# A change to a kernel

A Trainium2 kernel in raw Bass. Each change is traced through the code before it is run; then its result is given, and at the end why.

## The inputs

From the reference program:

~~~python
kernel_name = 'mk_seq_postln_d1_jaxref_r4_0ec9a3'
~~~

The reference program's inputs, by name, type and shape:

~~~text
L0_attn_hidden_states: float32 [4, 1024, 512]
L0_attn_Wq: float32 [512, 512]
L0_attn_Wk: float32 [512, 512]
L0_attn_Wv: float32 [512, 512]
L0_attn_Wo: float32 [512, 512]
L0_attn_learnable_bias: float32 [32, 256]
L0_attn_softmax_offset: float32 [32]
L0_ffn_weight: float32 [512, 512]
L0_ffn_bias: float32 [512]
~~~

## The kernel

This version passes the check below. Parts that the changes do not touch are left out, as marked.

~~~python
from contextlib import ExitStack
import numpy as np
import concourse.bass as bass
from concourse import mybir
FP32 = mybir.dt.float32
FP32R = mybir.dt.float32r
BF16 = mybir.dt.bfloat16
I32 = mybir.dt.int32
ALU = mybir.AluOpType
ACT = mybir.ActivationFunctionType
AX = mybir.AxisListType
P = 128
B, S, DM = 4, 1024, 512
H, D = 32, 16
# ... lines 15 to 18 left out
HG = 4
G = H // HG
TOK = B * S
NK = DM // P
CH = 512
NCH = S // CH
NB = S // P
BAND = 3 * P
EXT = 512
PARTS = 3
STACK = 6 * D
ROWS = STACK + PARTS
VW = 2 * D
VS = D + 1
NEG = -1.0e30
LOWEST = -3.0e38
EPS = 1.0e-5
QBLK = 32
# ... lines 37 to 55 stand in the diff
    for I in range(NB):
        end = P * (I + 1)
        if end <= CH:
            out.append((I, 0, end))
        else:
            cut = min(end - BAND, CH)
            out += [(I, 0, cut), (I, cut, end)]
    return out
MAX_UNITS = max_units()
# ... lines 65 to 76 stand in the diff
PAIRS = B * 8
BESIDE_0 = 12
PLACES = 6
FIRST_ORDER = [(0, k) for k in range(NM)] + [(1, k) for k in range(4)] + [(0, "M")] + [(1, k) for k in range(4, NM)]
# ... lines 81 to 83 left out
def beside(pair, place):
    slot = (pair - BESIDE_0) * PLACES + place
    slots = (PAIRS - BESIDE_0) * PLACES
    found = [m for m in range(2 * NM) if m * slots // (2 * NM) == slot] if slot >= 0 else []
    assert len(found) < 2
    return found[0] if found else None
def part_turn(pair):
    def buf(pair):
# ... lines 92 to 100 stand in the diff
    return [sum(v_turn(x)[0] == i for x in range(pair)) for i in range(2)]
def ring_order(first, last):
    order = []
    for b in range(B):
        more = not (last and b >= B - AHEAD)
        for u in range(NU):
            if more:
                order += [(b, k) for ks in units_beside(u) for k in ks]
            if u == MT_LEFT and not (last and b > B - AHEAD):
                order.append((b - 1, "M"))
            if not (first and b == 0) and u == OT_LEFT:
                order.append((b - 1, "O1"))
# ... lines 113 to 119 left out
FIRST_GROUP, MIDDLE, LAST_GROUP = range(3)
# ... lines 121 to 136 left out
        self.before = FIRST_USES[n, k]
# ... lines 138 to 141 left out
FIRST = 8
# ... lines 143 to 154 left out
def build(nc, hT, h, wqT, wkT, wvT, woT, bias, bias_rev, offset, wff, bff, cos, sin, out):
    ctx = ExitStack()
    with ctx:
# ... lines 158 to 172 left out
        q_stack = sb("q_stack", [P, 4, HG, S], BF16)
        k_stack = sb("k_stack", [P, 4, HG, S], BF16)
        probs = sb("probs", [P, 3, HG, CH])
        v_sb = sb("v_sb", [P, 2, NB, HG * VW])
        bias_q = sb("bias_q", [P, HG, BAND])
        bias_s = sb("bias_s", [P, 2, 2, BAND])
# ... lines 179 to 182 left out
        bias_r = (bias_r0, bias_r1)
# ... lines 184 to 188 left out
        ident_r = sb("ident_r", [P, P], FP32R)
# ... lines 190 to 206 left out
        hT_in = [stack[:, 3, :, :].rearrange("p a t -> p (a t)").bitcast(FP32)[:, 3 * CH:4 * CH]
                 for stack in (q_stack, k_stack)] + [work[:, 3, :], hT_in3[:, :]]
        rope_cos = [rope_tables[:, 0, :], rope_tables[:, 1, :]]
        rope_sin = [o_sb[:, 0, :], o_sb[:, 1, :]]
        arena = probs[:, :, :, :].rearrange("p a b t -> p (a b) t")
        rot = [(arena[:, 0:2, :], arena[:, 8:10, :])[x % 2] for x in range(PAIRS - 2)] + \
            [attn[:, 0:2, :], attn[:, 16:18, :]]
        raw = [(arena[:, 2:4, :], arena[:, 4:6, :], arena[:, 6:8, :])[x % 3] for x in range(PAIRS - 2)] + \
            [attn[:, 2:4, :], attn[:, 18:20, :]]
        rest = arena[:, 10:12, :]
# ... lines 217 to 225 stand in the diff
        ps_o = ps[:, 7, :]
        st3 = [q_stack[:, i, :, :].rearrange("p a t -> p (a t)").bitcast(FP32) for i in range(4)] + \
              [k_stack[:, i, :, :].rearrange("p a t -> p (a t)").bitcast(FP32) for i in range(4)]
        def wide(i, half):
# ... lines 230 to 266 left out
        zero = sb("zero", [P, 2])
# ... lines 268 to 276 left out
        ones_set = sem("ones_set")
# ... lines 278 to 289 left out
        hT_lo = sem("hT_lo")
# ... lines 291 to 293 left out
        raw_read_dve = sem("raw_read_dve")
        sin_ready = sem("sin_ready")
        rot_ready = sem("rot_ready")
        rot_hi = sem("rot_hi")
        rest_ready = sem("rest_ready")
        rot_mid = sem("rot_mid")
        rot_lo = sem("rot_lo")
        parts_stored = [sem(f"parts_stored{i}") for i in range(4)]
        v_ready = sem("v_ready")
        v_stored = [sem(f"v_stored{i}") for i in range(2)]
# ... lines 304 to 309 left out
        seeded = sem("seeded")
# ... lines 311 to 357 left out
        def _(sp):
# ... lines 359 to 365 left out
            def load_rope(c, r):
                for table, src in ((rope_cos, cos), (rope_sin, sin)):
                    sp.dma_start(table[r], src[:, r, c * CH:(c + 1) * CH]).then_inc(rope_loaded[r], 16)
# ... lines 369 to 384 left out
            def load_stack(g, b, buf):
                def rows(scr, s0, ns):
                    return scr[s0:s0 + ns, :, bass.ds(g * HG, HG), b * S:(b + 1) * S]\
                        .rearrange("s d h t -> (s d) h t")
                for r, s in enumerate(Q_PART):
                    sp.dma_start(q_stack[D * r:D * (r + 1), buf, :, :], rows(q_parts, s, 1))\
                        .then_inc(stack_loaded[buf], 16)
                for r, ns in K_DMAS:
# ... lines 393 to 399 stand in the diff
                return bass.AP(tensor=vectors.tensor, offset=head * EXT,
                               ap=[[1, P], [EXT, heads], [1, BAND]])
            def load_bias_q(g, hl):
                sp.dma_start(bias_q[:, hl:hl + 1, :], skewed(ext_q_dram, g * HG + hl, 1))\
                    .then_inc(bias_q_loaded[hl], 16)
            def load_bias_k(g):
                sp.dma_start(bias_in, skewed(ext_k_dram, g * HG, HG)).then_inc(bias_in_loaded, 16)
            def load_shift(n, buf):
                wait_then_address(shift_split, n + 1)
                for s in range(PARTS):
                    sp.dma_start(q_stack[STACK + s:STACK + s + 1, buf, :, :]
                                 .rearrange("p h (i t) -> p (h i) t", t=P),
                                 shift_parts[:, s, :]).then_inc(shift_loaded[buf], 16)
            def store_parts(done):
                b, c, q = done // 8, done // 4 % 2, done % 4
                dst = (q_parts, k_parts)[q // 2]
                buf = part_turn(done)[0]
                wait_then_address(rot_lo, done + 1)
                for s in range(PARTS):
                    for a in range(2):
                        row = a * HALF + (q % 2) * 4
                        sp.dma_start(
                            dst[s, row:row + 4, :, b * S + c * CH:b * S + (c + 1) * CH]
                            .rearrange("d h t -> (d h) t"),
                            part_bufs[buf][:, s, a, :]).then_inc(parts_stored[buf], 16)
            def wait_parts(pairs):
                for i in range(4):
# ... lines 427 to 433 stand in the diff
                    sp.wait_ge(ext_stored, 16 * 2)
# ... lines 435 to 469 stand in the diff
            store_parts(PAIRS - 1)
            wait_parts(PAIRS)
            for i in range(2):
                sp.wait_ge(v_stored[i], FIRST + 16 * v_uses(PAIRS)[i])
            load_shift(1, 1)
            def phase2(g, kind):
                last = kind == LAST_GROUP
                for b in range(B):
                    n = g * B + b
                    more = not (last and b >= B - AHEAD)
# ... lines 480 to 490 left out
                    if not (last and b == B - 1):
                        wait_then_address(pv_done, FIRST + n * NT)
                        gv, bv = ahead(g, b, 1)
                        load_v(gv, bv, bv % 2)
                    if b == 1 and not last:
                        for hl in range(HG):
                            wait_then_address(ring_read, Use(g, b, (hl + 1) * NMU - 1, kind).before + 1)
# ... lines 498 to 508 left out
            def iteration(at):
                if at(3).exists and at(5).exists:
                    wait_then_address(y_read, FIRST + W3 * (at(3).s + 1))
# ... lines 512 to 521 left out
        def _(pe):
# ... lines 523 to 526 left out
            def maxima(g, b, ks, use_of):
                for k in ks:
                    I, c0, c1 = MAX_UNITS[k % NMU]
                    hl = k // NMU
                    if k == 0:
                        pe.wait_ge(stack_loaded[b], 16 * 9 * (g + 1))
                    use = use_of(k)
                    wait_use(use)
# ... lines 535 to 575 stand in the diff
                wait_use(use)
                for i in range(4):
                    mm = pe.transpose(ps_ring[:, use.bank, i * P:(i + 1) * P],
                                      o_sb[:, c, i * P:(i + 1) * P], ident[:, :])
                mm.then_inc(ring_filled, 1)
            def transpose_shift(n, use):
                pe.wait_ge(shift_steps, 4 * n + 2)
                wait_use(use)
                pe.transpose(ps_ring[0:HG * NB, use.bank, 0:P], shift[:, :], ident[:, :]).then_inc(ring_filled, 1)
            def transpose_weight(kt, use):
                pe.wait_ge(wq_steps, 24)
                wait_use(use)
                for nt in range(NK):
                    mm = pe.transpose(ps_ring[:, use.bank, :].bitcast(BF16)[:, nt * P:(nt + 1) * P],
                                      wq_nat[:, nt, kt * P:(kt + 1) * P], ident16[:, :])
                mm.then_inc(ring_filled, 1)
# ... lines 592 to 600 left out
            def products(chunk, i, kt):
                tile = chunk * 12 + i
                w = 2 if i % 3 == 2 else i // 6
                for first, second in ((0, 0), (0, 1), (1, 0)):
# ... lines 605 to 611 left out
                    mm = pe.matmul(ps[:, RING + tile % PBANKS, :], lhsT, rhs, start=(kt == 0 and first + second == 0),
                                   stop=(kt == NK - 1 and first == 1))
                return mm
            def begin(tile):
                if tile >= PBANKS:
# ... lines 617 to 619 left out
                    else:
                        pe.wait_ge(raw_ready, FIRST + old // 3 + 1)
                        pe.wait_ge(raw_read_dve, FIRST + old // 3 + 1)
            for chunk in range(2 * B):
                for kt in range(NK):
# ... lines 625 to 627 left out
                    for i in range(2):
                        if kt == 0:
                            begin(12 * chunk + i)
                        mm = products(chunk, i, kt)
# ... lines 632 to 634 left out
                for i in range(2, 9):
# ... lines 636 to 638 left out
                    for kt in range(NK):
                        if chunk == 0 and i in (2, 6):
                            pe.wait_ge(w_lo[w], kt + 1)
                        mm = products(chunk, i, kt)
# ... lines 643 to 647 left out
                for kt in range(NK):
                    for i in range(9, 12):
                        if kt == 0:
                            begin(12 * chunk + i)
                        mm = products(chunk, i, kt)
# ... lines 653 to 667 left out
            def phase2(g, kind):
                last = kind == LAST_GROUP
# ... lines 670 to 701 left out
            def transpose_attn(s, par):
                pe.wait_ge(at_evac, FIRST + s)
                for w in range(W3):
                    for kt in range(NK):
                        mm = pe.transpose(ps_at[:, w, kt * P:(kt + 1) * P],
                                          attn[:, s * W3 + w, kt * P:(kt + 1) * P], ident[:, :])
                mm.then_inc(at_t, 1)
            def out_projection(s, par, w):
# ... lines 710 to 713 left out
                for kt in range(NK):
                    mm = pe.matmul(ps_y[t % 3], at_T[par][:, w, kt * P:(kt + 1) * P], wo_sb[:, kt, :],
                                   start=(kt == 0), stop=(kt == NK - 1))
                mm.then_inc(y_done, 1)
            def transpose_quantised(s, par):
                pe.wait_ge(a_ready, FIRST + s + 1)
                pe.wait_ge(a_evac, FIRST + s)
                for w in range(W3):
                    for kt in range(NK):
                        mm = pe.transpose(ps_a[:, w, kt * P:(kt + 1) * P], aq[par][:, w, kt * P:(kt + 1) * P],
                                          ident16[:, :])
                mm.then_inc(a_t, 1)
            def linear(s, par):
                pe.wait_ge(a_evac, FIRST + s + 1)
                pe.wait_ge(z_read, FIRST + s)
                for w in range(W3):
                    pe.matmul(ps_z[:, w, :], ones_bf, bff_parts, start=True, stop=False)
                    for kt in range(NK):
                        mm = pe.matmul(ps_z[:, w, :], aq_T[par][:, w, kt * P:(kt + 1) * P], wq_T[:, kt, :],
                                       start=False, stop=(kt == NK - 1))
                mm.then_inc(z_done, 1)
# ... lines 735 to 749 left out
        def _(act):
            start_counters(act, [raw_ready, v_ready, exp_done, o_copied, at_evac, a_evac, out_ready])
            def take_up(n):
# ... lines 753 to 755 left out
                if n >= 3:
                    act.wait_ge(rot_ready, FIRST + 2 * (n - 2))
                if bank < 7:
                    act.activation(raw[n], ps[:, bank:bank + 2, :], ACT.Copy).then_inc(raw_ready, 1)
                else:
                    act.activation(raw[n][:, 0, :], ps[:, 7, :], ACT.Copy)
                    act.activation(raw[n][:, 1, :], ps[:, RING, :], ACT.Copy).then_inc(raw_ready, 1)
            def take_values(n):
# ... lines 764 to 770 stand in the diff
                buf, turn = part_turn(n)
                act.wait_ge(rot_ready, FIRST + 2 * n + 2)
                act.wait_ge(parts_stored[buf], FIRST + 96 * turn)
                act.activation(part_bufs[buf][:, 0, :, :], rot[n], ACT.Copy).then_inc(rot_hi, 1)
# ... lines 775 to 781 stand in the diff
                elif kt == 0:
                    act.wait_ge(w_loaded[NK if w == 2 else NK + 1], 16)
                act.activation(w_r[:, 0, w, kt, :], w_in[{0: 0, 2: 1, 1: 2}[w]][:, kt, :], ACT.Copy,
                               scale=1.0 if w else SCALE).then_inc(w_hi[w], 1)
            def operand_hi(chunk, kt):
                act.wait_ge(hT_loaded[kt], 16 * (chunk + 1))
                if chunk and kt < NK - 1:
                    act.wait_ge(hT_left, (NK - 1) * (chunk - 1) + kt + 1)
                elif chunk:
                    act.wait_ge(proj_done, 12 * chunk)
                act.activation(hT_r[:, 0, kt, :], hT_in[kt], ACT.Copy).then_inc(hT_hi, 1)
            for kt in range(NK):
                weight_hi(0, kt)
                operand_hi(0, kt)
# ... lines 796 to 801 stand in the diff
                    operand_hi(done // 4 + 1, 3)
                take_up(done)
                if done:
                    second_part(done - 1)
                take_values(done)
                if done % 4 == 2 and more:
                    operand_hi(done // 4 + 1, 0)
                if done < PAIRS - 1:
                    first_part(done)
                if done % 4 == 2 and more:
# ... lines 812 to 837 stand in the diff
                        seed(g, u // 2 + 1, n * NU + u + 1)
                elif u % 2 and more:
                    seed(*more, 0, n * NU + u + 1)
            def copy_out(n, c, done):
                act.wait_ge(pv_done, FIRST + n * NT + done)
                act.activation(o_sb[:, c, :], ps_o, ACT.Copy).then_inc(o_copied, 1)
# ... lines 844 to 847 left out
            act.wait_ge(raw_read_dve, FIRST + 32)
            seed(0, 0)
            def phase2(g, kind):
                last = kind == LAST_GROUP
                for b in range(B):
                    n = g * B + b
                    for u in range(NU):
# ... lines 855 to 866 stand in the diff
                            copy_out(n, 0, T_OF_CHUNK[0])
                    if not (last and b >= B - AHEAD):
                        exp_off(n + 2, (b + 2) % B)
                    if last and b == B - 1:
                        copy_out(n, 1, NT)
            groups(act, phase2)
            def copy_attn_T(s, par):
                act.wait_ge(at_t, s + 1)
                act.activation(at_T[par], ps_at, ACT.Copy).then_inc(at_evac, 1)
            def copy_quantised_T(s, par):
                act.wait_ge(a_t, s + 1)
                act.activation(aq_T[par], ps_a, ACT.Copy).then_inc(a_evac, 1)
            def root(which, s, par, stats_done, done):
                act.wait_ge(stats_done, s * 6 + 4)
                act.activation(std[:, which, par, :], mv[:, which, par, :, 1], ACT.Sqrt,
                               bias=eps[:, :]).then_inc(done, 1)
            def normalise(which, s, par, stats_done, dst, src, done):
                act.wait_ge(stats_done, s * 6 + 6)
                for w in range(W3):
                    act.activation(dst[:, w, :], src[:, w, :], ACT.Identity,
                                   bias=nmr[:, which, par, w:w + 1], scale=rstd[:, which, par, w:w + 1])\
                        .then_inc(done, 1)
# ... lines 889 to 910 left out
            act.wait_ge(pv_done, FIRST + 32 * NT)
            iterations3(iteration)
        @block.gpsimd
        def _(pool):
            start_counters(pool, [sin_ready, a_ready])
# ... lines 916 to 920 left out
            pool.wait_ge(ident_set, 1)
            pool.affine_select(out=ident[:, :], in_=ident[:, :], compare_op=ALU.not_equal, fill=1.0,
                               base=0, pattern=[[-1, P]], channel_multiplier=1).then_inc(ident_ready, 1)
# ... lines 924 to 933 stand in the diff
            pool.tensor_copy(ident_r[:, :], ident[:, :]).then_inc(ident_ready, 1)
            def turn_by_sine(b, pair):
                c, q = pair // 4, pair % 4
# ... lines 937 to 939 left out
                pool.tensor_tensor(turned, turned, rope_sin[q % 2].unsqueeze(1).broadcast_to([P, 2, CH]),
                                   ALU.mult).then_inc(sin_ready, 1)
            def operand_lo(chunk, kt):
                pool.wait_ge(hT_hi, NK * chunk + kt + 1)
                pool.tensor_tensor(hT_r[:, 1, kt, :], hT_in[kt], hT_r[:, 0, kt, :].bitcast(FP32),
                                   ALU.subtract).then_inc(hT_lo, 1)
            def take_bias(g, par):
                pool.wait_ge(bias_in_loaded, 16 * (g + 1))
                hi, lo = bias_r[par][:, 0, :, :], bias_r[par][:, 1, :, :]
                pool.tensor_copy(hi, bias_in[:, 0:2, ::-1]).then_inc(bias_split, 1)
                pool.wait_ge(bias_split, 3 * g + 1)
                pool.tensor_tensor(lo, bias_in[:, 0:2, ::-1], hi.bitcast(FP32), ALU.subtract)\
                    .then_inc(bias_split, 1)
                pool.tensor_copy(bias_s[:, par, :, :], bias_in[:, 2:HG, ::-1])\
# ... lines 954 to 959 stand in the diff
                    chunk = 2 * b + pair // 4 + 1
                    if pair % 4 == 2 and chunk < 2 * B:
                        for kt in range(NK):
                            operand_lo(chunk, kt)
                    if pair == 0 and b >= 2:
                        pool.wait_ge(sin_ready, FIRST + 8 * b + 1)
                    if (b, pair) == (2, 0):
                        take_bias(0, 0)
                        pool.wait_ge(bias_split, 3)
                    if (b, pair) == (3, 0):
                        for i in (0, 2):
# ... lines 971 to 976 stand in the diff
            pool.memset(k_stack[STACK:ROWS, 3, :, :], 1.0).then_inc(ones_set, 1)
            pool.wait_ge(ones_set, 5)
            for g in range(1, G):
# ... lines 980 to 984 left out
            pool.wait_ge(pv_done, FIRST + 32 * NT)
            def scale_q(s, par):
                pool.wait_ge(x2_ready, 2 * (s + 1))
                pool.wait_ge(q_steps, s * 5 + 5)
                pool.tensor_tensor(qs[par].rearrange("p w (q e) -> p (w q) e", e=QBLK),
                                   x2[s % 4].rearrange("p w (q e) -> p (w q) e", e=QBLK),
                                   qinv[:, par * 2 * NQ:(par + 1) * 2 * NQ].unsqueeze(2)
                                   .broadcast_to([P, 2 * NQ, QBLK]), ALU.mult).then_inc(q_scaled, 1)
                pool.wait_ge(q_scaled, 2 * s + 1)
                pool.tensor_scalar(qs[par], qs[par], 6.0, -6.0, ALU.min, ALU.max).then_inc(q_scaled, 1)
            def unscale_q(s, par):
                pool.wait_ge(round_steps, s * 4 + 4)
                pool.tensor_tensor(aq[par].rearrange("p w (q e) -> p (w q) e", e=QBLK),
                                   rounded.rearrange("p w (q e) -> p (w q) e", e=QBLK),
                                   qscale[:, par * 2 * NQ:(par + 1) * 2 * NQ].unsqueeze(2)
                                   .broadcast_to([P, 2 * NQ, QBLK]), ALU.mult).then_inc(a_ready, 1)
# ... lines 1001 to 1009 left out
        def _(dve):
            start_counters(dve, [raw_read_dve, rot_ready, y_read, z_read])
            for w in (0, 2, 1):
                for kt in range(NK):
                    dve.wait_ge(w_hi[w], kt + 1)
                    dve.scalar_tensor_tensor(w_r[:, 1, w, kt, :], w_in[{0: 0, 2: 1, 1: 2}[w]][:, kt, :],
                                             1.0 if w else SCALE, w_r[:, 0, w, kt, :].bitcast(FP32),
                                             ALU.mult, ALU.subtract).then_inc(w_lo[w], 1)
            def max_unit(g, k, par, use):
                I, c0, c1 = MAX_UNITS[k % NMU]
                hl = k // NMU
                band0 = max(P * (I + 1) - BAND, 0)
                far = min(c1, band0) - c0
                slot = 1 if c0 == 0 else 2
# ... lines 1024 to 1080 left out
            def third_part(pair):
                buf = part_turn(pair)[0]
                dve.wait_ge(rot_mid, pair + 1)
                dve.tensor_tensor(part_bufs[buf][:, 2, :, :], rest, part_bufs[buf][:, 1, :, :],
                                  ALU.subtract).then_inc(rot_lo, 1)
                dve.wait_ge(rot_lo, pair + 1)
            def by_cosine(n):
# ... lines 1088 to 1093 left out
                if bank < 7:
                    dve.tensor_tensor(rot[n], ps[:, bank:bank + 2, :],
                                      cosines.unsqueeze(1).broadcast_to([P, 2, CH]), ALU.mult)\
                        .then_inc(raw_read_dve, 1)
                else:
                    dve.tensor_tensor(rot[n][:, 0, :], ps[:, 7, :], cosines, ALU.mult)
                    dve.tensor_tensor(rot[n][:, 1, :], ps[:, RING, :], cosines, ALU.mult).then_inc(raw_read_dve, 1)
            def rotate(n):
                dve.wait_ge(raw_read_dve, FIRST + n + 1)
                dve.wait_ge(sin_ready, FIRST + n + 1)
                for a, op in ((0, ALU.subtract), (1, ALU.add)):
                    dve.tensor_tensor(rot[n][:, a, :], rot[n][:, a, :], raw[n][:, 1 - a, :],
                                      op).then_inc(rot_ready, 1)
            def take_rest(n):
                dve.wait_ge(rot_ready, FIRST + 2 * n + 2)
                dve.wait_ge(rot_hi, n + 1)
                dve.tensor_tensor(rest, rot[n], part_bufs[part_turn(n)[0]][:, 0, :, :],
                                  ALU.subtract).then_inc(rest_ready, 1)
# ... lines 1112 to 1123 left out
            for n in range(PAIRS):
# ... lines 1125 to 1129 left out
                last = n == PAIRS - 1
                by_cosine(n)
                maximum(n, 4)
                maximum(n, 5)
# ... lines 1134 to 1150 stand in the diff
            def by_block(t):
                return t.rearrange("p w (q e) -> p (w q) e", e=QBLK)
            def per_block(t, par):
                return t[:, par * W3 * NQ:(par + 1) * W3 * NQ]
            def spread(t, par):
                return per_block(t, par).unsqueeze(2).broadcast_to([P, W3 * NQ, QBLK])
# ... lines 1157 to 1225 left out
            def phase2(g, kind):
                last = kind == LAST_GROUP
# ... lines 1228 to 1360 left out
~~~

## The check

Each version is built for the chip and then run in the instruction-level simulator with its race detector on. The run must end, and the outputs must be finite and agree with the reference within bounds. A version can fail by a data race, a semaphore race, a deadlock, NaN or inf, wrong values, a read of memory that it has not written, or a refusal by the build. The simulator fills memory that was never written with NaN and refuses most reads of bytes that still belong to an earlier tile.

## Change 1, to the kernel above

~~~diff
--- before.py
+++ after.py
@@ -37,19 +37,22 @@
 TINY = 2.0 ** -124
 Q_PART = (0, 0, 0, 1, 1, 2)
 K_DMAS = ((0, 3), (3, 2), (5, 1))
-TILES = [(c, J) for c in range(NCH) for J in range(4 * (c + 1))]
+TILES = [(c, js) for c in range(NCH) for js in [[J] for J in range(4 * c + 2)] + [[4 * c + 2, 4 * c + 3]]]
 NT = len(TILES)
 NU = 2 * NT
-T_OF_CHUNK = (4, NT)
-def tile_cols(T):
-    c, J = TILES[T]
-    i0 = max(P * J, CH * c)
-    return c, J, i0, CH * (c + 1) - i0
-def band_cols(T):
-    c, J, i0, w = tile_cols(T)
-    b0 = i0 - P * J
-    return b0, max(0, min(BAND - b0, w))
-BANDED = [T for T in range(NT) if band_cols(T)[1]]
+T_OF_CHUNK = (3, NT)
+def pieces(T):
+    c, js = TILES[T]
+    found, at = [], 0
+    for J in js:
+        i0 = max(P * J, CH * c)
+        w, b0 = CH * (c + 1) - i0, i0 - P * J
+        found.append((J, i0, w, at, b0, max(0, min(BAND - b0, w))))
+        at += w
+    return found
+def width(T):
+    return sum(piece[2] for piece in pieces(T))
+BANDED = [T for T in range(NT) if any(piece[5] for piece in pieces(T))]
 NBAND = len(BANDED)
 def max_units():
     out = []
@@ -65,12 +68,12 @@
 NMU = len(MAX_UNITS)
 NM = HG * NMU
 AHEAD = 2
-SPREAD = 22
+SPREAD = 18
 def units_beside(u):
     ks = list(range(min(NM, NM * u // SPREAD), min(NM, NM * (u + 1) // SPREAD)))
     return ks[:1], ks[1:]
 PV_LEFT, EVAC_LEFT, OT_LEFT = 1, 1, 4
-EVAC_0, OT_0, MT_LEFT = 9, 13, 1
+EVAC_0, OT_0, MT_LEFT = 7, 11, 1
 W_UNITS = (6, 8, 10, 12)
 RING = 3
 PBANKS = 5
@@ -92,9 +95,7 @@
         return pair % 4 if pair < PAIRS - 8 else 1 + 2 * (pair % 2)
     return buf(pair), sum(buf(x) == buf(pair) for x in range(pair))
 def v_turn(pair):
-    def slot(pair):
-        return pair % 2 if pair < PAIRS - 8 else 1
-    return slot(pair), sum(slot(x) == slot(pair) for x in range(pair))
+    return pair % 2, pair // 2
 def parts_uses(pair):
     return [sum(part_turn(x)[0] == i for x in range(pair)) for i in range(4)]
 def v_uses(pair):
@@ -217,9 +218,10 @@
         part_bufs = [stack[:, i, :, :].rearrange("p a t -> p (a t)")[:, 0:PARTS * 2 * CH]
                      .rearrange("p (s a t) -> p s a t", s=PARTS, a=2)
                      for stack in (q_stack, k_stack) for i in (2, 3)]
-        v_kept = v_sb[:, :, :, :].rearrange("p r j w -> p r (j w)")[:, :, 0:NB * HG * VS]
-        v_in = v_kept.rearrange("p r (j w) -> p r j w", j=NB)
-        v_out = v_kept.rearrange("p r (h w) -> p r h w", w=VS)
+        v_flat = v_sb[:, :, :, :].rearrange("p r j w -> p (r j w)")
+        v_places = [v_flat[:, i * NB * HG * VS:(i + 1) * NB * HG * VS] for i in range(3)]
+        v_in = [v_places[i].rearrange("p (j w) -> p j w", j=NB) for i in (0, 2)]
+        v_out = [v_places[i].rearrange("p (h w) -> p h w", w=VS) for i in (1, 2)]
         ps = ctx.enter_context(nc.psum_tensor("ps", [P, 8, CH], FP32))
         ps_ring = ps[:, 0:RING, :]
         ps_s = ps[:, 3:7, :].rearrange("p (r a) t -> p r a t", r=2)
@@ -393,7 +395,7 @@
                     sp.dma_start(k_stack[D * r:D * (r + ns), buf, :, :], rows(k_parts, 0, ns))\
                         .then_inc(stack_loaded[buf], 16)
             def load_v(g, b, buf):
-                sp.dma_start(v_in[:, buf, :, :],
+                sp.dma_start(v_in[buf],
                              v_dram[b * S:(b + 1) * S, bass.ds(g * HG * VS, HG * VS)]
                              .rearrange("(j p) w -> p j w", p=P)).then_inc(v_loaded[buf], 16)
             def skewed(vectors, head, heads):
@@ -427,7 +429,7 @@
                     sp.wait_ge(parts_stored[i], FIRST + 96 * parts_uses(pairs)[i])
             def loads_beside(b, q):
                 if (b, q) == (1, 1):
-                    sp.wait_ge(ones_set, 1)
+                    sp.wait_ge(ones_set, 3)
                     sp.wait_ge(w_lo[1], NK)
                     wait_parts(8)
                     load_stack(0, 0, 0)
@@ -435,35 +437,35 @@
                     for hl in range(HG):
                         load_bias_q(0, hl)
                     load_bias_k(0)
-                if (b, q) == (2, 2):
+                if (b, q) == (2, 1):
                     wait_parts(16)
                     load_stack(0, 1, 1)
-                if (b, q) == (3, 2):
+                if (b, q) == (3, 1):
                     wait_parts(24)
                     load_stack(0, 2, 2)
                 if (b, q) == (3, 4):
-                    sp.wait_ge(v_stored[0], FIRST + 16 * v_uses(24)[0])
-                    sp.wait_ge(v_stored[1], FIRST + 16 * v_uses(8)[1])
+                    for i in range(2):
+                        sp.wait_ge(v_stored[i], FIRST + 16 * v_uses(8)[i])
                     load_v(0, 0, 0)
-                if (b, q) == (3, 1):
+                if (b, q) == (3, 2):
                     load_shift(0, 0)
             for b in range(B):
                 for pair in range(8):
                     c, q = pair // 4, pair % 4
+                    chunk, done = 2 * b + c, 8 * b + pair
+                    if q == 3 and chunk < 2 * B - 1 or q == 0 and chunk:
+                        sp.wait_ge(raw_read_dve, FIRST + done)
+                        sp.wait_ge(sin_ready, FIRST + done)
+                        load_rope((c + 1) % 2 if q == 3 else c, (done - 1) % 2)
                     slot = v_turn(8 * b + pair)[0]
                     wait_then_address(v_ready, FIRST + b * 8 + pair + 1)
                     sp.dma_start(
                         v_dram[b * S + c * CH + q * P:b * S + c * CH + (q + 1) * P, :]
-                        .rearrange("p (h w) -> p h w", w=VS), v_out[:, slot]).then_inc(v_stored[slot], 16)
-                    chunk, done = 2 * b + c, 8 * b + pair
+                        .rearrange("p (h w) -> p h w", w=VS), v_out[slot]).then_inc(v_stored[slot], 16)
                     if q == 1 and chunk < 2 * B - 1:
                         sp.wait_ge(hT_lo, NK * (chunk + 1))
                         for kt in range(NK):
                             load_hT(chunk + 1, kt)
-                    if q == 3 and chunk < 2 * B - 1 or q == 0 and chunk:
-                        sp.wait_ge(raw_read_dve, FIRST + done)
-                        sp.wait_ge(sin_ready, FIRST + done)
-                        load_rope((c + 1) % 2 if q == 3 else c, (done - 1) % 2)
                     if b or pair:
                         store_parts(8 * b + pair - 1)
                     loads_beside(b, pair)
@@ -535,41 +537,43 @@
                     pe.matmul(ps_ring[:, use.bank, 0:c1 - c0], q_stack[0:STACK, b, hl, I * P:(I + 1) * P],
                               k_stack[0:STACK, b, hl, c0:c1], start=True, stop=True).then_inc(ring_filled, 1)
             def scores(g, b, n, u, between):
-                c, J, i0, w = tile_cols(u // 2)
                 if u == 0:
                     if isinstance(n, int) and n == 3:
                         pe.wait_ge(ones_set, 5)
                     pe.wait_ge(shift_loaded[b], 16 * PARTS * (g + 1))
                     pe.wait_ge(bias_split, 3 * (g + 1))
                 pe.wait_ge(exp_done, slot_free(n * NU + u, 2))
-                b0, bw = band_cols(u // 2)
-                in_bank = bw and u % 2
+                in_bank = bool(u // 2 in BANDED and u % 2)
                 if in_bank:
                     pe.wait_ge(seeded, n * NBAND + BANDED.index(u // 2) + 1)
                 for hh in range(2):
                     hl = 2 * (u % 2) + hh
-                    mm = pe.matmul(ps_s[:, u % 2, hh, 0:w], k_stack[0:ROWS, b, hl, J * P:(J + 1) * P],
-                                   q_stack[0:ROWS, b, hl, i0:i0 + w], start=not in_bank,
-                                   stop=bool(in_bank or not bw), skip_group_check=bool(in_bank))
-                    if bw and not in_bank:
-                        for s in range(2):
-                            rhs = bias_r[g % 2][:, s, hl, b0:b0 + bw]
-                            mm = pe.matmul(ps_s[:, u % 2, hh, 0:bw], ident_r[:, :], rhs,
-                                           start=False, stop=(s == 1))
+                    for J, i0, w, at, b0, bw in pieces(u // 2):
+                        mm = pe.matmul(ps_s[:, u % 2, hh, at:at + w], k_stack[0:ROWS, b, hl, J * P:(J + 1) * P],
+                                       q_stack[0:ROWS, b, hl, i0:i0 + w], start=not in_bank,
+                                       stop=in_bank or not bw, skip_group_check=in_bank)
+                        if bw and not in_bank:
+                            for s in range(2):
+                                mm = pe.matmul(ps_s[:, u % 2, hh, at:at + bw], ident_r[:, :],
+                                               bias_r[g % 2][:, s, hl, b0:b0 + bw],
+                                               start=False, stop=(s == 1))
                     if hh == 0:
                         between()
                 mm.then_inc(scored, 1)
             def pv(g, b, n, T):
-                c, J, i0, w = tile_cols(T)
+                c = TILES[T][0]
                 pe.wait_ge(exp_done, FIRST + n * NU + 2 * T + 2)
                 if T == 0:
                     pe.wait_ge(v_loaded[b % 2], 16 * (g * 2 + b // 2 + 1))
-                if J == 0:
+                if T in (0, T_OF_CHUNK[0]):
                     pe.wait_ge(o_copied, FIRST + n * 2 + c)
-                for hl in range(HG):
-                    mm = pe.matmul(ps_o[VW * hl:VW * hl + VS, i0 - CH * c:CH],
-                                   v_in[:, b % 2, J, VS * hl:VS * (hl + 1)], probs[:, T % 3, hl, 0:w],
-                                   start=(J == 0), stop=(T + 1 in T_OF_CHUNK))
+                last_block = TILES[T][1][-1] if T + 1 in T_OF_CHUNK else None
+                for J, i0, w, at, _, _ in pieces(T):
+                    for hl in range(HG):
+                        mm = pe.matmul(ps_o[VW * hl:VW * hl + VS, i0 - CH * c:CH],
+                                       v_in[b % 2][:, J, VS * hl:VS * (hl + 1)],
+                                       probs[:, (n * NT + T) % 3, hl, at:at + w],
+                                       start=(J == 0), stop=(J == last_block))
                 mm.then_inc(pv_done, 1)
             def transpose_out(n, c, use):
                 pe.wait_ge(o_copied, FIRST + n * 2 + c + 1)
@@ -764,7 +768,7 @@
                 act.wait_ge(proj_done, 3 * n + 3)
                 slot, turn = v_turn(n)
                 act.wait_ge(v_stored[slot], FIRST + 16 * turn)
-                act.activation(v_out[:, slot, :, 0:D],
+                act.activation(v_out[slot][:, :, 0:D],
                                ps[:, RING + (3 * n + 2) % PBANKS, :].rearrange("p (h d) -> p h d", d=D), ACT.Copy)\
                     .then_inc(v_ready, 1)
             def first_part(n):
@@ -775,7 +779,6 @@
             def second_part(n):
                 act.wait_ge(rest_ready, n + 1)
                 act.activation(part_bufs[part_turn(n)[0]][:, 1, :, :], rest, ACT.Copy).then_inc(rot_mid, 1)
-            act.wait_ge(ones_set, 3)
             def weight_hi(w, kt):
                 if w == 0:
                     act.wait_ge(w_loaded[kt], 16)
@@ -796,6 +799,7 @@
             for w in (2, 1):
                 for kt in range(NK):
                     weight_hi(w, kt)
+            act.wait_ge(ones_set, 2)
             for done in range(PAIRS):
                 more = done // 4 + 1 < 2 * B
                 if done % 4 == 3 and more:
@@ -812,26 +816,25 @@
                     operand_hi(done // 4 + 1, 1)
                     operand_hi(done // 4 + 1, 2)
             def exp_unit(g, b, n, u):
-                c, J, i0, w = tile_cols(u // 2)
+                w = width(u // 2)
                 act.wait_ge(scored, FIRST + n * NU + u + 1)
                 act.wait_ge(pv_done, slot_free(n * NT + u // 2, 3))
                 if n == 0 and u == 4:
                     act.wait_ge(rot_lo, 32)
                 pr = u % 2
-                act.activation(probs[:, (u // 2) % 3, 2 * pr:2 * pr + 2, 0:w], ps_s[:, pr, :, 0:w],
+                act.activation(probs[:, (n * NT + u // 2) % 3, 2 * pr:2 * pr + 2, 0:w], ps_s[:, pr, :, 0:w],
                                ACT.Exp).then_inc(exp_done, 1)
             def seed(g, T, done=0):
-                c, J, i0, w = tile_cols(T)
-                b0, bw = band_cols(T)
                 if T == 0:
                     act.wait_ge(bias_split, 3 * (g + 1))
                 act.wait_ge(exp_done, FIRST + done)
                 act.sem_inc(act_passed, 1)
-                if w > bw:
-                    act.activation(ps_s[:, 1, :, bw:w], zero[:, :].unsqueeze(2).broadcast_to([P, 2, w - bw]),
-                                   ACT.Copy)
-                act.activation(ps_s[:, 1:2, :, 0:bw], bias_s[:, bass.ds(g % 2, 1), :, b0:b0 + bw], ACT.Copy)\
-                    .then_inc(seeded, 1)
+                for _, _, w, at, b0, bw in pieces(T):
+                    if w > bw:
+                        act.activation(ps_s[:, 1, :, at + bw:at + w],
+                                       zero[:, :].unsqueeze(2).broadcast_to([P, 2, w - bw]), ACT.Copy)
+                    copied = act.activation(ps_s[:, 1, :, at:at + bw], bias_s[:, g % 2, :, b0:b0 + bw], ACT.Copy)
+                copied.then_inc(seeded, 1)
             def seed_after(g, n, u, more):
                 if u % 2 and u + 2 < NU:
                     if u // 2 + 1 in BANDED:
@@ -855,12 +858,12 @@
                         exp_unit(g, b, n, u)
                         if n == 0 and u == 0:
                             first_part(PAIRS - 1)
-                        if n == 0 and u == 2:
-                            second_part(PAIRS - 1)
                         if n == 0 and u == 4:
                             for k in range(AHEAD):
                                 exp_off(k, k)
                         seed_after(g, n, u, (g,) if b < B - 1 else () if last else (g + 1,))
+                        if n == 0 and u == 1:
+                            second_part(PAIRS - 1)
                         if (b or kind != FIRST_GROUP) and u == EVAC_LEFT:
                             copy_out(n - 1, 1, NT)
                         if u == EVAC_0:
@@ -924,10 +927,8 @@
             pool.wait_ge(ident_ready, 1)
             pool.tensor_copy(ident16[:, :], ident[:, :]).then_inc(ident_ready, 1)
             pool.wait_ge(ident_ready, 2)
-            pool.memset(k_stack[STACK:ROWS, 0:2, :, :], 1.0).then_inc(ones_set, 1)
-            pool.wait_ge(ones_set, 1)
             for r in range(2):
-                pool.memset(v_out[:, r, :, D:VS], 1.0).then_inc(ones_set, 1)
+                pool.memset(v_out[r][:, :, D:VS], 1.0).then_inc(ones_set, 1)
             pool.memset(mx[:, :, :, :, :], LOWEST).then_inc(ident_ready, 1)
             pool.memset(eps[:, :], EPS).then_inc(ident_ready, 1)
             pool.memset(zero[:, :], 0.0).then_inc(zero_set, 1)
@@ -954,6 +955,9 @@
                     .then_inc(bias_split, 1)
             for kt in range(NK):
                 operand_lo(0, kt)
+            pool.wait_ge(hT_lo, NK)
+            pool.memset(k_stack[STACK:ROWS, 0:2, :, :], 1.0).then_inc(ones_set, 1)
+            pool.wait_ge(ones_set, 3)
             for b in range(B):
                 for pair in range(8):
                     turn_by_sine(b, pair)
@@ -971,6 +975,12 @@
                             pool.wait_ge(parts_stored[i], FIRST + 96 * parts_uses(24)[i])
                         pool.memset(k_stack[STACK:ROWS, 2, :, :], 1.0).then_inc(ones_set, 1)
                         pool.wait_ge(ones_set, 4)
+            for n in (PAIRS - 2, PAIRS - 1):
+                pool.wait_ge(rot_ready, FIRST + 2 * PAIRS)
+                pool.wait_ge(rot_mid, n + 1)
+                buf = part_turn(n)[0]
+                pool.tensor_tensor(part_bufs[buf][:, 2, :, :], rest, part_bufs[buf][:, 1, :, :],
+                                   ALU.subtract).then_inc(rot_lo, 1)
             pool.wait_ge(sin_ready, FIRST + 32)
             pool.wait_ge(rot_lo, 32)
             pool.wait_ge(parts_stored[3], FIRST + 96 * parts_uses(PAIRS)[3])
@@ -1134,17 +1144,17 @@
                 maximum(n + 1, 0)
                 rotate(n)
                 maximum(n + 1, 1)
-                if n:
+                if n and not last:
                     third_part(n - 1)
                 if last:
                     dve.wait_ge(v_ready, FIRST + 32)
                     seam(0)
+                    dve.wait_ge(rot_lo, PAIRS - 1)
                 maximum(n + 1, 2)
                 take_rest(n)
                 maximum(n + 1, 3)
             for k in range(1, SEAM):
                 seam(k)
-            third_part(PAIRS - 1)
             dve.wait_ge(sin_ready, FIRST + 32)
             MASK = 0x7F800000
             ROUND = 1.5 * 2.0 ** 22
~~~

### Trace

1. The hunks in order:
 - Tile table: `TILES` holds lists of J and `pieces`/`width` replace `tile_cols`/`band_cols`. `T_OF_CHUNK`, `SPREAD`, `EVAC_0` and `OT_0` shrink.
 - `v_turn` alternates always. `v_places` cuts `v_sb` into three.
 - SP: `v_in[buf]`, `ones_set` 3, moved `load_stack`, `load_shift` and `load_rope`, and a new `v_stored` wait.
 - PE: `scores` and `pv` loop over pieces in banks 3-6 and 7. The `probs` slot becomes `(n * NT + T) % 3`.
 - ACT: `v_out[slot]`, the `ones_set` wait moved and lowered to 2, `exp_unit`, `seed`, and an earlier `second_part(31)`.
 - Pool: the `k_stack` ones memset is later, and Pool takes the third parts of pairs 30 and 31.
 - DVE: those two third parts go, and a `rot_lo` 31 wait is added.

2. Table by hand. c=0 gives [0],[1],[2,3] and c=1 gives [0]..[5],[6,7], so NT = 3+7 = 10 and NU = 20. Widths are 512, 384, 256+128 = 384, then 512 for J=0..4 of c=1, 384 for J=5, and 384. All fit one bank of 512 fp32. `BANDED` is T = 0,1,2,5,6,7,8,9, so NBAND = 8. T=3 and T=4 have b0 = 512 and 384, hence bw = 0.

3. `units_beside`: MAX_UNITS has 4 + 2·4 = 12 entries, so NM = 48. With SPREAD 18 the last k falls at u = 17 < 20, so all 48 units are issued. The batch's ring uses stay 48 plus M, O1 and O0. OT_0 = 11 and EVAC_0 = 7 moved by two units, as one tile of chunk 0 went.

4. Does the second `start=True` in a bank harm the first piece? Even u, T=2, hh=0: scores J=2 to columns 0:256 with start, two bias matmuls, the last with stop. Then J=3 to 256:384 with start. The Trainium skill's PSUM page says `first_mm` clears bits of the whole bank and not data. The first piece has no later matmul, so its sums stand.

5. Odd u uses `start=False` onto ACT's seed. The same page warns that such a matmul adds only where the bit is set. Banks 5 and 6 were last written by projection tiles, whose operands are built on lines left out. The output slice names all CH columns, so bits for 512 columns are set. In phase 2, T=3 and T=4 start over all 512 columns and set them again, and banded tiles never clear. Bits remain set.

6. Does `seed` cover every column? T=0: zero 384:512, bias 0:384. T=5: bw = 128, zero 128:512. T=2: 0:256 and 256:384, each w == bw. All columns up to `width(T)` are written. `copied.then_inc` sits on the last ACT write and ACT is strict FIFO. PE waits n·8+index+1, one increment per banded tile, and the counts agree. Shapes are [P,2,bw] on both sides.

7. `probs` slots. Old NT = 12 was a multiple of 3, so T % 3 sufficed. Now n=0,T=9 takes slot 0, and n=1,T=0 takes (10)%3 = 1. The exp wait `slot_free(n * NT + u // 2, 3)` counts the same sequence, and PE reads the same formula. Writer and reader agree at n=31,T=9: 319%3 = 1 on both.

8. Can that formula be built if n is a runtime value? `isinstance(n, int)` hints that n may be an expression in middle groups, while `bias_r[g % 2]` indexes a Python tuple on PE. `groups` is left out. `bias_s[:, g % 2, ...]` replaces a `bass.ds`, so the same question holds there. Nothing printed shows a refusal; this stays open.

9. `pv`: T=2 has last_block 3, so J=2 has stop False and J=3 True; T=9 stops at J=7. Start is at J=0 only (T=0 and T=3), each behind `o_copied`. Each hl has its own quadrant of bank 7, so the clears stay apart. `pv_done` increments once per T: `copy_out(n, 0, 3)` at u=7 needs pv of T=2, which needs exp of u=5. That precedes u=7 on ACT; PE's issue point is left out.

10. V places: 8·4·17 = 544 elements each, 3·544 = 1632 of 2·8·128 = 2048, in bounds. Outputs are places 1 and 2, loads 0 and 2. `load_v(0,0,0)` at (3,4) writes place 0, which no store reads. It waits both `v_stored` at 8+64, all of batch 0's stores. Place 2 is loaded in phase 2, after `v_stored` waits of all 16 uses each. Any other alias of `v_sb`, in the gap 544:1024, would be on lines left out.

11. Ones for V: two memsets precede ACT's `ones_set` 2 wait, ahead of the first `take_values`. The third increment comes later on Pool. Could it arrive before the first two? The Trainium skill calls the Pool queue strict FIFO and says an instruction completes when all eight cores are done. It says cores may run on into the next instruction. Each core finishes in order, so the joined completions keep order.

12. `k_stack[96:99, 0:2]` memset now follows the first `operand_lo` calls. In the earlier order any phase-1 writer of those partitions would have destroyed the ones, so none is there. Its reader, `scores`, comes after `stack_loaded`, whose first DMA waits `ones_set` 3. Maxima read only 0:96. ACT's removed wait closes no cycle: Pool's `hT_hi` wait needs ACT, and ACT's `ones_set` 2 needs only the earlier memsets.

13. SP moves. (2,1) is pair 17: `wait_parts(16)` covers pairs 0-15. Pair 16's store already required `first_part(16)` to see the old count. (3,1) is pair 25: parts buffers 0 and 2 are unused from pair 24, and their stores are waited for. The pool memset of `k_stack` buffer 2 touches 96:99, disjoint from 0:96. `load_rope` at q=3 keeps its waits for pairs 0..done-1, and r=0 was last used by q=2. Moving it ahead of the V store drops no needed wait.

14. Third parts. DVE now does pairs 0..29. Pool for 30 waits `rot_ready` 8+64 and `rot_mid` 31. `rot_mid` follows `rest_ready` 31, after DVE's own `rot_lo` 30, so the increments are ordered. DVE's `rot_lo` 31 wait guards `rest` before `take_rest(31)`. Pool for 31 waits `rot_mid` 32. Operands are all SBUF, legal for Pool.

15. Cycle check at the seam. ACT blocks after u=1 in `second_part(31)` for `rest_ready` 32. DVE needs `rot_hi` 32 (ACT, after u=0), `v_ready` 32 (done), `seam(0)`, and `rot_lo` 31 (Pool). Pool needs `rotate(31)`, issued earlier on DVE. `maximum(32, ...)` finds no unit. PE can reach scores of u=3 meanwhile. `seam(0)` is left out, but it is the first seam unit and was already ahead of `take_rest`. No cycle on printed lines.

16. `rest` is arena 10:12, in `probs` slot 2. Exp of u=4 (n=0) overwrites that slot and waits `rot_lo` 32, now Pool's last read. Slots 0 and 1 at u=0..3 do not hold `rest`. That closes the overlap.

17. Weighing: no printed line gives a fault. The riskiest new access is the rotated `probs` slot over 10 tiles, closed by `slot_free(n * NT + u // 2, 3)` using the same count as both slot expressions. What remains is a build refusal of that index if n is an expression, then a hidden alias of `v_sb`. The forecast is a pass.

Verdict before the run: it passes the check (chance of passing: 71 in 100).

### Result

The version passed the check. It also gave the right result on a Trainium2 chip.

## Why change 1 passed

A near version deadlocked:

~~~text
DeadlockException: Deadlock detected!
simulate(): machine quiescent with 18 timeline(s) still parked — deadlock:
  Core 0: DVE waits for ACT, ACT waits for PE, PE waits for DVE.
  Core 0: DVE is stuck at I-17698 (TensorTensor, kernel.py:1088): rot_mid (Sem140) is 31 and must be >= 32. ACT I-13222 (Activation, kernel.py:782) would add 1, but comes 2 instructions after I-13219, where ACT is stuck.
  Core 0: ACT is stuck at I-13219 (EventSemaphore, just before kernel.py:826): scored (Sem172) is 10 and must be >= 11. PE I-2947 (Matmult, kernel.py:558) would add 1, but comes 3 instructions after I-2944, where PE is stuck; 637 more instructions would add to it.
[cut]
~~~

From that version to this one (the hunks that bear on the fault; 11 others are left out):

~~~diff
--- before.py
+++ after.py
@@ -860,10 +859,10 @@
                         if n == 0 and u == 0:
                             first_part(PAIRS - 1)
-                        if n == 0 and u == 2:
-                            second_part(PAIRS - 1)
                         if n == 0 and u == 4:
                             for k in range(AHEAD):
                                 exp_off(k, k)
                         seed_after(g, n, u, (g,) if b < B - 1 else () if last else (g + 1,))
+                        if n == 0 and u == 1:
+                            second_part(PAIRS - 1)
                         if (b or kind != FIRST_GROUP) and u == EVAC_LEFT:
                             copy_out(n - 1, 1, NT)
@@ -976,4 +976,10 @@
                         pool.memset(k_stack[STACK:ROWS, 2, :, :], 1.0).then_inc(ones_set, 1)
                         pool.wait_ge(ones_set, 4)
+            for n in (PAIRS - 2, PAIRS - 1):
+                pool.wait_ge(rot_ready, FIRST + 2 * PAIRS)
+                pool.wait_ge(rot_mid, n + 1)
+                buf = part_turn(n)[0]
+                pool.tensor_tensor(part_bufs[buf][:, 2, :, :], rest, part_bufs[buf][:, 1, :, :],
+                                   ALU.subtract).then_inc(rot_lo, 1)
             pool.wait_ge(sin_ready, FIRST + 32)
             pool.wait_ge(rot_lo, 32)
@@ -1139,9 +1145,10 @@
                 rotate(n)
                 maximum(n + 1, 1)
-                if n:
+                if n and not last:
                     third_part(n - 1)
                 if last:
                     dve.wait_ge(v_ready, FIRST + 32)
                     seam(0)
+                    dve.wait_ge(rot_lo, PAIRS - 1)
                 maximum(n + 1, 2)
                 take_rest(n)
@@ -1149,5 +1156,4 @@
             for k in range(1, SEAM):
                 seam(k)
-            third_part(PAIRS - 1)
             dve.wait_ge(sin_ready, FIRST + 32)
             MASK = 0x7F800000
~~~

The riskiest point is the handover from projections to attention, where ACT, PE and DVE feed each other. In the near version ACT ran `exp_unit` of u=2 before `second_part(PAIRS - 1)`. The message has ACT waiting for `scored` 11 = 8+3, which is u=2, while DVE waits for `rot_mid` 32, which only that `second_part` adds. PE is the third side. I-2944 is likely the key matmul that `between()` issues: u=2 then needs exactly three matmuls (one score, two bias) up to I-2947. PE's wait on DVE is probably for a ring bank that DVE frees only after `third_part(PAIRS - 1)`.

This version cuts the cycle twice. `if n == 0 and u == 1:` puts `second_part` ahead of the wait for u=2. Pool takes the third parts of pairs 30 and 31, so DVE no longer waits for `rot_mid` 32. Its new `dve.wait_ge(rot_lo, PAIRS - 1)` is safe: Pool needs `rotate(31)`, already issued, and `second_part(30)`, which ACT issues before phase 2. Which cut alone would suffice is not run.

In the starting kernel `SPREAD` 22 put four key units beside u=0 and u=1. With 18 it is five, so PE reaches the ring limit sooner, likely the protection lost. The rule, a cyclic wait among in-order queues, comes from the code and the message.

The trace in hindsight. The forecast was right. Step 15 decided it: it traced `rest_ready`, `rot_lo` 31 and `rotate(31)` and found no cycle, though it did not count key units or see that `second_part` before u=2 matters. Its "PE can reach scores of u=3 meanwhile" is likely false: in the near version PE was held inside u=2 even with DVE already at `third_part(PAIRS - 1)`, which comes after `take_rest(31)`. The conclusion stands, since nothing before `second_part(PAIRS - 1)` on ACT needs those scores. Step 17 instead ranked the `probs` slot riskiest.

Step 16 is false in "Exp of u=4 (n=0) overwrites that slot": u=4 writes heads 0 and 1, arena 8:10. `rest`, arena 10:12, is overwritten by u=5, later in ACT's order and so still behind the `rot_lo` 32 wait.

The result settles step 8 (the index builds) and step 10 (no harmful alias in `v_sb`). Steps 5, 8, 9, 10 and 15 rested partly on left-out lines; step 12 inferred the absence of other writers.

To carry over. When a change packs more PE work beside early attention steps, list for each engine what it must finish before its next wait at the phase handover. Check that leftover projection work on ACT and DVE is not queued behind scores that need a ring bank that DVE frees only after that work.
